# A change to a kernel

A Trainium2 kernel in raw Bass. Each change is traced through the code before it is run; then its result is given, and at the end why.

## The inputs

From the reference program:

~~~python
kernel_name = 'mk_xattn_ffn_d1_seqx_r2_2a2aad'
~~~

The reference program's inputs, by name, type and shape:

~~~text
x: float32 [4, 2048, 512]
ctx_1024: float32 [4, 128, 512]
mask_BxS2_bf1: bool [4, 128]
L0_xattn_Wq: float32 [512, 1024]
L0_xattn_bq: float32 [1024]
L0_xattn_Wk: float32 [512, 1024]
L0_xattn_bk: float32 [1024]
L0_xattn_Wv: float32 [512, 1024]
L0_xattn_bv: float32 [1024]
L0_xattn_Wo: float32 [1024, 512]
L0_xattn_bo: float32 [512]
L0_ffn_W_r: float32 [512, 512]
L0_ffn_W_k: float32 [512, 512]
L0_ffn_W_v: float32 [512, 512]
L0_ffn_mu_r: float32 [512]
L0_ffn_mu_k: float32 [512]
~~~

## The kernel

This version passes the check below. Parts that the changes do not touch are left out, as marked.

~~~python
import numpy as np
import concourse.bass as bass
from concourse import mybir
from contextlib import ExitStack
F32, F32R, U8 = mybir.dt.float32, mybir.dt.float32r, mybir.dt.uint8
ALU, ACT, AX = mybir.AluOpType, mybir.ActivationFunctionType, mybir.AxisListType
P = 128
B, S, D = 4, 2048, 512
KEYS, HEADS, DH = 128, 16, 64
HD = HEADS * DH
DC = D // P
PAIRS = HEADS // 2
TOK = 256
TT = TOK // P
TPB = S // TOK
TILES = B * TPB
# ... lines 17 to 22 left out
ONE = 1
# ... lines 24 to 27 left out
def norm_stages(nc, t):
# ... lines 29 to 32 left out
    st = small[:, 0:6, :].rearrange("p a b -> p (a b)").rearrange("p (j s) -> p j s", j=TT)
    mv = small[:, 6:8, :]
    ve, y0, ya, rstd, nmr = (small[:, i, :] for i in range(8, 13))
    def statistics(dve, n):
        dve.wait_ge(xa_in, 16 * n + 16)
        for j in range(TT):
            nc.vector.bn_stats(st[:, j, :], xa[:, j, :]).then_inc(stats, 1)
        dve.drain()
        for j in range(TT):
            nc.vector.bn_aggr(mv[:, j, :], st[:, j, :]).then_inc(stats, 1)
        dve.wait_ge(stats, 2 * TT * n + 2 * TT)
        nc.vector.tensor_scalar(ve, mv[:, :, 1], EPS, None, ALU.add).then_inc(var_ready, 1)
# ... lines 45 to 49 left out
    def rstd_newton(dve, n):
        dve.wait_ge(ln_y0, 2 * n + 2)
        dve.wait_ge(xn_ready, TT * n)
# ... lines 53 to 56 left out
        nc.vector.tensor_scalar(ya, ya, -0.5, 1.5, ALU.mult, ALU.add).then_inc(newton, 1)
# ... lines 58 to 68 left out
def part1(nc, t, d):
    with ExitStack() as ctx:
# ... lines 71 to 77 left out
        ctxn = sb("ctxn", [P, B, D])
        c_h, c_l = sb("c_h", [P, DC, B * KEYS], F32R), sb("c_l", [P, DC, B * KEYS], F32R)
        kout_h, kout_l = sb("kout_h", [P, 4, B * KEYS], F32R), sb("kout_l", [P, 4, B * KEYS], F32R)
# ... lines 81 to 85 left out
        mask8 = sb("mask8", [P, B, KEYS], U8)
        mask = kout_h[:, 3, :].bitcast(F32).rearrange("p (b k) -> p b k", b=B)
        sel = kout_l[:, 3, :].bitcast(F32).rearrange("p (b k) -> p b k", b=B)
        diag, ranked = (v32[:, i, :].rearrange("p (b k) -> p b k", b=B) for i in range(2))
        of_batch = sb("of_batch", [P, 4, B])
# ... lines 91 to 93 left out
        small_in, mask_in, ctx_in = sem("small_in"), sem("mask_in"), sem("ctx_in")
        raw_in = [sem(f"raw_in{i}") for i in range(3)]
        w_hi, wlo_pool, wlo_dve = sem("w_hi"), sem("wlo_pool"), sem("wlo_dve")
        dve_step = sem("p1_dve_step")
        sel_ready = sem("sel_ready")
        ctx_t, c_hi, c_lo = sem("ctx_t"), sem("c_hi"), sem("c_lo")
        k_mm, k_hi, k_lo = sem("k_mm"), sem("k_hi"), sem("k_lo")
        v_mm, v_f, v_hi, v_lo = sem("v_mm"), sem("v_f"), sem("v_hi"), sem("v_lo")
        kv_out = [sem(f"kv_out{i}") for i in range(4)]
        statistics, rsqrt_seed, rstd_newton, normalise = norm_stages(nc, t)
        jobs = []
        for w, th, tl in ((d["Wk"], wk_h, wk_l), (d["Wv"], wv_h, wv_l), (d["Wq"], t["wq_h"], t["wq_l"])):
            v = w.rearrange("(c p) n -> p c n", p=P)
            for i in range(2):
                n = slice(512 * i, 512 * i + 512)
                jobs.append((v[:, :, n], th[:, :, n], tl[:, :, n]))
        v = d["Wo"].rearrange("(c p) n -> p c n", p=P)
        jobs += [(v[:, 4 * i:4 * i + 4, :], t["wo_h"][:, 4 * i:4 * i + 4, :], t["wo_l"][:, 4 * i:4 * i + 4, :]) for i in range(2)]
        def raw_ready(eng, i):
            eng.wait_ge(raw_in[i % 3], 16 * (i // 3 + 1))
        with nc.Block() as block:
            @block.sync
            def _(sp):
                sp.dma_start(mask8[:, :, :], d["mask"].partition_broadcast(P)).then_inc(mask_in, 16)
                sp.dma_start(ident[:, :], d["ident"]).then_inc(mask_in, 16)
                sp.dma_start(ramp[:, :], d["ramp"]).then_inc(mask_in, 16)
                sp.dma_start(ramp_col[:, :], d["ramp_col"]).then_inc(mask_in, 16)
                sp.dma_start(ctxn[:, :, :], d["ctx"].rearrange("b k d -> k b d")).then_inc(ctx_in, 16)
                sp.wait_ge(filled, 2)
                for i, m in enumerate((kout_h, kout_l)):
                    sp.dma_start(d["fill"][i:i + 1, :], m[0:1, 0:2, :].bitcast(F32).rearrange("p a n -> p (a n)")).then_inc(fill_out, 16)
                x_t = d["x"].rearrange("(n j p) d -> n p j d", p=P, j=TT)
                for i, (src, _, _) in enumerate(jobs):
                    if i >= 3:
                        sp.wait_ge(wlo_pool, i - 2)
                        sp.wait_ge(wlo_dve, i - 2)
                    sp.dma_start(raw[i % 3], src).then_inc(raw_in[i % 3], 16)
                    if i == 1:
                        sp.dma_start(bk_col[:, :], d["bk"].rearrange("(c p) -> p c", p=P), allow_slow_non_contiguous=True).then_inc(small_in, 16)
                        sp.dma_start(t["bq_col"][:, :], d["bq"].rearrange("(c p) -> p c", p=P), allow_slow_non_contiguous=True).then_inc(small_in, 16)
                        sp.dma_start(t["bo_row"][:, :], d["bo"].partition_broadcast(P)).then_inc(small_in, 16)
                    if i == 4:
                        sp.wait_ge(ctx_t, DC)
                        sp.dma_start(bv_row, d["bv"].partition_broadcast(P)).then_inc(bv_in, 16)
                    if i == 2:
                        sp.dma_start(t["xa"], x_t[0]).then_inc(t["xa_in"], 16)
                sp.wait_ge(t["xn_ready"], TT)
                sp.dma_start(t["xa"], x_t[1]).then_inc(t["xa_in"], 16)
                sp.wait_ge(small_in, 48)
            @block.scalar
            def _(act):
                nc.scalar.preload_act_table_set("natural_log_exp_and_others")
                def weight_hi(i):
                    raw_ready(act, i)
                    nc.scalar.activation(jobs[i][1], raw[i % 3], ACT.Identity).then_inc(w_hi, 1)
                def store(parts, at_h, at_l, i, hi, lo):
                    act.wait_ge(lo, i + 1)
                    act.wait_ge(hi, i + 1)
                    act.dma_start(parts[0][at_h], kout_h[:, i % 4, :].bitcast(F32)).then_inc(kv_out[i % 4], 16)
                    act.dma_start(parts[1][at_l], kout_l[:, i % 4, :].bitcast(F32)).then_inc(kv_out[i % 4], 16)
                def store_keys(c):
                    at = (slice(None), c, slice(None))
                    store((d["k_h"], d["k_l"]), at, at, c, k_hi, k_lo)
                def store_values(i):
                    half, b = i // B, i % B
                    at = (slice(None), b, slice(half * 512, half * 512 + 512))
                    store((d["v_h"], d["v_l"]), at, at, i, v_hi, v_lo)
                weight_hi(0)
                for c in range(DC):
                    act.wait_ge(ctx_t, c + 1)
                    nc.scalar.activation(c_h[:, c, :], ps[4 + c][:, :], ACT.Identity).then_inc(c_hi, 1)
                weight_hi(1)
                rsqrt_seed(act, 0)
                weight_hi(2)
                for j in range(TT):
                    normalise(act, 0, j)
                act.wait_ge(small_in, 48)
                act.wait_ge(fill_out, 32)
                for c in range(PAIRS):
                    act.wait_ge(k_mm, c + 1)
                    if c >= 4:
                        act.wait_ge(kv_out[c % 4], 32)
                    nc.scalar.activation(kout_h[:, c % 4, :], ps[c % 4][:, :], ACT.Identity,
                                         bias=bk_col[:, c:c + 1]).then_inc(k_hi, 1)
                    if c:
                        store_keys(c - 1)
                    if c in (1, 4, 6):
                        weight_hi({1: 3, 4: 4, 6: 5}[c])
                store_keys(PAIRS - 1)
                for i in range(2 * B):
                    act.wait_ge(v_f, i + 1)
                    act.wait_ge(kv_out[i % 4], 32 * (PAIRS // 4 + i // 4))
                    nc.scalar.activation(kout_h[:, i % 4, :], v32[:, i % 2, :], ACT.Identity).then_inc(v_hi, 1)
                    if i:
                        store_values(i - 1)
                    if i in (1, 3):
                        weight_hi(6 + i // 2)
                store_values(2 * B - 1)
                for i in range(4):
                    act.wait_ge(kv_out[i], 32 * (PAIRS + 2 * B) // 4)
            @block.gpsimd
            def _(pool):
                nc.gpsimd.memset(kout_h[:, 0:2, :].bitcast(F32), 0.0).then_inc(filled, 1)
                nc.gpsimd.memset(kout_l[:, 0:2, :].bitcast(F32), 1.0).then_inc(filled, 1)
                for i, (_, th, tl) in enumerate(jobs):
                    pool.wait_ge(w_hi, i + 1)
                    nc.gpsimd.tensor_tensor(tl[:, 0:2, :], raw[i % 3][:, 0:2, :], th[:, 0:2, :], ALU.subtract).then_inc(wlo_pool, 1)
            @block.vector
            def _(dve):
                steps = [0]
                def chained(ins):
                    steps[0] += 1
                    ins.then_inc(dve_step, 1)
                    dve.wait_ge(dve_step, steps[0])
                bcast = lambda x: x.unsqueeze(1).broadcast_to([P, B, KEYS])
                dve.wait_ge(mask_in, 64)
                chained(nc.vector.tensor_copy(mask[:, :, :], mask8[:, :, :]))
                chained(nc.vector.tensor_tensor(diag[:, :, :], mask[:, :, :], bcast(ident[:, :]), ALU.mult))
                chained(nc.vector.tensor_tensor(ranked[:, :, :], mask[:, :, :], bcast(ramp[:, :]), ALU.mult))
                chained(nc.vector.tensor_reduce(best[:, :], ranked[:, :, :], axis=AX.X, op=ALU.max))
                chained(nc.vector.tensor_reduce(mcol[:, :], diag[:, :, :], axis=AX.X, op=ALU.add))
                chained(nc.vector.tensor_scalar(first[:, :], best[:, :], ramp_col[:, 0:1], None, ALU.is_equal))
                chained(nc.vector.tensor_tensor(first[:, :], first[:, :], mcol[:, :], ALU.mult))
                chained(nc.vector.tensor_scalar(nfirst[:, :], first[:, :], -1.0, None, ALU.mult))
                for b in range(B):
                    chained(nc.vector.tensor_scalar(ranked[:, b, :], mask[:, b, :], nfirst[:, b:b + 1], first[:, b:b + 1], ALU.mult, ALU.add))
                nc.vector.tensor_tensor(sel[:, :, :], ranked[:, :, :], diag[:, :, :], ALU.add).then_inc(sel_ready, 1)
# ... lines 221 to 236 left out
                for c in range(PAIRS):
                    dve.wait_ge(k_hi, c + 1)
                    if c >= 4:
                        dve.wait_ge(kv_out[c % 4], 32)
                    nc.vector.scalar_tensor_tensor(kout_l[:, c % 4, :], ps[c % 4][:, :], bk_col[:, c:c + 1],
                                                   kout_h[:, c % 4, :], ALU.add, ALU.subtract).then_inc(k_lo, 1)
                    if c in (2, 5, 7):
                        weight_lo(3 + c // 3)
                def value_lo(i):
                    dve.wait_ge(v_hi, i + 1)
                    nc.vector.tensor_tensor(kout_l[:, i % 4, :], v32[:, i % 2, :], kout_h[:, i % 4, :], ALU.subtract).then_inc(v_lo, 1)
                dve.wait_ge(bv_in, 16)
                for i in range(2 * B):
                    half = i // B
                    dve.wait_ge(v_mm, i + 1)
                    if i >= 2:
                        dve.wait_ge(v_lo, i - 1)
                    nc.vector.tensor_tensor(v32[:, i % 2, :], ps[i % 4][:, :], bv_row[:, half * 512:half * 512 + 512], ALU.add).then_inc(v_f, 1)
# ... lines 255 to 258 left out
                value_lo(2 * B - 1)
            @block.tensor
            def _(pe):
                pe.wait_ge(ctx_in, 16)
                pe.wait_ge(sel_ready, 1)
                for c in range(DC):
                    for b in range(B):
# ... lines 266 to 269 left out
                for c in range(PAIRS):
# ... lines 271 to 273 left out
                    if c >= 4:
                        pe.wait_ge(k_lo, c - 3)
# ... lines 276 to 279 left out
                for i in range(2 * B):
                    half, b = i // B, i % B
                    n, key = slice(half * 512, half * 512 + 512), slice(b * KEYS, (b + 1) * KEYS)
                    if b == 0:
                        pe.wait_ge(wlo_pool, 3 + half)
                        pe.wait_ge(wlo_dve, 3 + half)
                    if i < 4:
                        pe.wait_ge(k_lo, PAIRS - 3 + i)
# ... lines 288 to 293 left out
def part2(nc, t, d):
    with ExitStack() as ctx:
# ... lines 296 to 318 left out
        nmax, nmax_t = sb("nmax", [P, TT, HEADS]), sb("nmax_t", [PAIRS, 2, TOK], F32R)
        xr = sb("xr", [P, TT, D])
# ... lines 321 to 323 left out
        pq, px, py = [bank("pq0"), bank("pq1")], [bank("px0"), bank("px1")], [bank("py0"), bank("py1")]
# ... lines 325 to 328 left out
        xr_in, m_in, x1_out = sem("xr_in"), sem("m_in"), sem("x1_out")
# ... lines 330 to 334 left out
        oh_done, ol_done, xb_done = sem("oh_done"), sem("ol_done"), sem("xb_done")
        y_mm, y_read, x1_done = sem("y_mm"), sem("y_read"), sem("x1_done")
        AHEAD = 2
        x_t = d["x"].rearrange("(n j p) d -> n p j d", p=P, j=TT)
        x1_t = d["x1"].rearrange("(n j p) d -> n p j d", p=P, j=TT)
        def steps(eng, step):
            step(0, 0, 0, first=True, opens=True)
            with eng.Fori(0, B - 1) as b:
# ... lines 343 to 347 left out
            with eng.Fori(0, (TPB - 4) // 2) as i:
                step(i * 2 + (B - 1) * TPB + 1, B - 1, 1)
                step(i * 2 + (B - 1) * TPB + 2, B - 1, 0)
            step(TILES - 3, B - 1, 1, third_next=False)
            step(TILES - 2, B - 1, 0, third_next=False, after_next=False)
            step(TILES - 1, B - 1, 1, third_next=False, after_next=False, next_tile=False)
# ... lines 354 to 358 left out
        HALF = [slice(0, PAIRS // 2), slice(PAIRS // 2, PAIRS)]
        with nc.Block() as block:
            @block.sync
            def _(sp):
                def key_slice(part, b, r, half):
                    return d[part][r, HALF[half], bass.ts(b, KEYS)]
                def load_kg(b, half):
                    for h in range(2):
                        r = slice(h * DH, (h + 1) * DH)
                        sp.dma_start(kg[r, HALF[half], h, :].bitcast(F32), key_slice("k_h", b, r, half)).then_inc(kg_in[half], 16)
                def load_k(b, half):
                    for h in range(2):
                        r, p = slice(h * DH, (h + 1) * DH), HALF[half]
                        sp.dma_start(kz_h[r, p, h, :].bitcast(F32), key_slice("k_h", b, r, half)).then_inc(k_in[half], 16)
                        sp.dma_start(kz_l[r, p, h, :].bitcast(F32), key_slice("k_l", b, r, half)).then_inc(k_in[half], 16)
                        sp.dma_start(kb[0:DH, p, h, :].bitcast(F32), key_slice("k_h", b, r, half)).then_inc(k_in[half], 16)
                def load_v(b, half):
                    for part, to in (("v_h", v1_h), ("v_l", vz_l)):
                        src = d[part][:, bass.ts(b, 1), :].rearrange("p o (c h e) -> p (o c) h e", h=2, e=DH)
                        for h in range(2):
                            sp.dma_start(to[:, HALF[half], h, h * DH:(h + 1) * DH].bitcast(F32),
                                         src[:, HALF[half], h, :]).then_inc(v_in[half], 16)
                def load_x(n, to, s):
                    sp.dma_start(to[:, :, :], x_t[n]).then_inc(s, 16)
                def max_row(n, half):
                    sp.wait_ge(maxt_done, 2 * n + half + 1)
                    sp.dma_start(q_l[DH:DH + 1, half * PAIRS:(half + 1) * PAIRS, :].bitcast(F32),
                                 nmax_t[:, half, :].bitcast(F32)).then_inc(m_in, 16)
                sp.dma_start(mb[:, 0:1], t["mask_bias"][:, 0:1]).then_inc(mb_in[0], 16)
                for half in range(2):
                    load_kg(0, half)
# ... lines 390 to 393 left out
                for half in HALF:
                    sp.dma_start(kb[DH:DH + 1, half, :, :].bitcast(F32),
                                 d["fill"][1:2, :].rearrange("o (c h k) -> o c h k", c=PAIRS // 2, h=2)).then_inc(const_in, 16)
                for half in range(2):
                    load_k(0, half)
                for half in range(2):
                    load_v(0, half)
                sp.wait_ge(xn_ready, 2 * TT)
                load_x(2, xa, xa_in)
                max_row(0, 0)
                def store(R):
                    sp.wait_ge(x1_done, TT * R + TT + ONE)
                    sp.dma_start(x1_t[R], xr[:, :, :]).then_inc(x1_out, 16)
                def step(T, b, odd, switch=False, opens=False, third_next=True, after_next=True, next_tile=True, first=False):
                    if opens:
                        sp.wait_ge(exp_done, PAIRS * T + AHEAD)
                        sp.dma_start(mb[:, 1:2], t["mask_bias"][:, bass.ts(b, 1)]).then_inc(mb_in[1], 16)
                    if switch:
                        sp.wait_ge(g_mm, PAIRS * T + PAIRS // 2)
                        load_kg(b + 1, 0)
                    if not first:
                        sp.wait_ge(x1_out, T * 16)
                        load_x(T - 1, xr, xr_in)
                    max_row(T, 1)
                    if switch:
                        sp.wait_ge(g_mm, PAIRS * T + PAIRS)
                        load_kg(b + 1, 1)
                    if third_next:
                        sp.wait_ge(xn_ready, TT * T + 3 * TT)
                        load_x(T + 3, xa, xa_in)
                    if not next_tile:
                        sp.wait_ge(g_mm, PAIRS * TILES)
                        sp.wait_ge(q_mm, PAIRS * TILES)
                        sp.wait_ge(xt_done, 2 * TILES)
                        x1_first = d["x1"].rearrange("(n j p) d -> n p j d", p=P, j=T3)[0]
                        sp.dma_start(t["rows"][:, :, :], x1_first).then_inc(next_in, 16)
                        for i, w in enumerate(("W_k", "W_r", "W_v")):
                            sp.dma_start(t["wraw"][:, i, :].rearrange("p (c n) -> p c n", c=DC),
                                         d[w].rearrange("(c p) n -> p c n", p=P)).then_inc(next_in, 16)
                    if switch:
                        sp.wait_ge(s_mm, PAIRS * T + PAIRS // 2)
                        load_k(b + 1, 0)
                        sp.dma_start(mb[:, 0:1], t["mask_bias"][:, bass.ts(b + 1, 1)]).then_inc(mb_in[0], 16)
                        sp.wait_ge(pv_mm, PAIRS * T + PAIRS // 2 + AHEAD)
                        load_v(b + 1, 0)
                    if next_tile:
                        max_row(T + 1, 0)
                    if switch:
                        sp.wait_ge(s_mm, PAIRS * T + PAIRS)
                        load_k(b + 1, 1)
                    if not first:
                        store(T - 1)
                    if switch:
                        sp.wait_ge(pv_mm, PAIRS * T + PAIRS + AHEAD)
                        load_v(b + 1, 1)
                steps(sp, step)
                sp.wait_ge(x1_out, TILES * 16)
                load_x(TILES - 1, xr, xr_in)
                store(TILES - 1)
                sp.wait_ge(x1_out, TILES * 16 + 16)
                sp.wait_ge(next_in, 64)
            @block.tensor
            def _(pe):
                def transposes(n, k, bank=pg):
                    if k == 0:
                        pe.wait_ge(xn_ready, TT * n + TT)
                    for c in (2 * k, 2 * k + 1):
                        for j in range(TT):
                            at = (c % 2) * TOK + j * P
                            last = nc.tensor.transpose(bank[:, at:at + P], xn[:, j, c * P:(c + 1) * P], ident[:, :])
                    last.then_inc(xt_done, 1)
                def query(n, p, odd):
                    if p == 0:
                        pe.wait_ge(xl_done, 2 * n + 2)
                    if not (type(n) is int and n == 0 and p < 2):
                        pe.wait_ge(ql_done, PAIRS * n + p - 1)
                    w = slice(p * P, (p + 1) * P)
                    for k in range(DC):
                        last = split_passes(nc, pq[p % 2][:, 0:TOK], t["wq_h"][:, k, w], t["wq_l"][:, k, w],
                                            x_h[:, odd, k, :], x_l[:, odd, k, :], k == 0, k == DC - 1)
                    last.then_inc(q_mm, 1)
                def guard(n, p, batches=None):
                    if batches is not None and p % (PAIRS // 2) == 0:
                        pe.wait_ge(kg_in[p // (PAIRS // 2)], 16 * KG * batches)
                    pe.wait_ge(max_done, PAIRS * n + p)
                    pe.wait_ge(qh_done, PAIRS * n + p + 1)
                    for j in range(TT):
                        last = nc.tensor.matmul(pg[:, j * TOK:(j + 1) * TOK], q_h[:, p, j * P:(j + 1) * P],
                                                kg[:, p, :, :].rearrange("p h k -> p (h k)"), start=True, stop=True)
                    last.then_inc(g_mm, 1)
                def max_transpose(n, half, bank=pg):
                    for j in range(TT):
                        last = nc.tensor.transpose(bank[0:PAIRS, j * P:(j + 1) * P],
                                                   nmax[:, j, half * PAIRS:(half + 1) * PAIRS], ident[:, :])
                    last.then_inc(maxt_mm, 1)
                def scores(T, p, b):
                    if p % (PAIRS // 2) == 0:
                        half = p // (PAIRS // 2)
                        pe.wait_ge(m_in, 32 * T + 16 * half + 16)
                        pe.wait_ge(k_in[half], 16 * KK * b + 16 * KK)
                    pe.wait_ge(exp_done, PAIRS * T + p + AHEAD)
                    for h in range(2):
                        out = psc[:, h * TOK:(h + 1) * TOK]
                        nc.tensor.matmul(out, kz_h[:, p, h, :], q_h[:, p, :], start=True, stop=False)
                        nc.tensor.matmul(out, kz_l[:, p, h, :], q_h[:, p, :], start=False, stop=False)
                        last = nc.tensor.matmul(out, kb[:, p, h, :], q_l[:, 2 * p + h, :], start=False, stop=True)
                    last.then_inc(s_mm, 1)
                def values(T, p, b):
                    if p % (PAIRS // 2) == 0:
                        pe.wait_ge(v_in[p // (PAIRS // 2)], 16 * VV * b + 16 * VV)
                    pe.wait_ge(o_done, PAIRS * T + p - 2 + 1 + AHEAD)
                    pe.wait_ge(el_done, PAIRS * T + p + 1)
                    for h in range(2):
                        out, col = px[p % 2][:, h * TOK:(h + 1) * TOK], slice(h * TOK, (h + 1) * TOK)
                        last = split_passes(nc, out, v1_h[:, p, h, :], vz_l[:, p, h, :],
                                            e_h[:, p % 2, col], e_l[:, p % 2, col], True, True)
                    last.then_inc(pv_mm, 1)
                def output(R, c):
                    if c == 0:
                        pe.wait_ge(y_read, TT * R + ONE)
                    pe.wait_ge(ol_done, PAIRS * R + c + 1 + AHEAD)
                    for j in range(TT):
                        w = slice(j * P, (j + 1) * P)
                        last = split_passes(nc, py[j][:, :], o_h[:, c, w], o_l[:, c, w],
                                            t["wo_h"][:, c, :], t["wo_l"][:, c, :], c == 0, c == PAIRS - 1)
                        if c == PAIRS - 1:
                            last.then_inc(y_mm, 1)
# ... lines 521 to 537 left out
                for k in range(2):
                    transposes(0, k, py[k])
# ... lines 540 to 573 left out
                values(TILES - 1, PAIRS - 1, None)
                for c in range(PAIRS):
                    output(TILES - 1, c)
            @block.scalar
            def _(act):
                nc.scalar.preload_act_table_set("natural_log_exp_and_others")
                act.sem_inc(exp_done, AHEAD)
                act.sem_inc(inv0_done, ONE)
                def x_hi(n, k, odd, bank=pg):
                    if not (type(n) is int and n < 3):
                        act.wait_ge(x1_done, TT * (n - 3) + ONE)
# ... lines 585 to 593 left out
                def max_hi(n, half, bank=pg):
                    act.wait_ge(maxt_mm, 2 * n + half + 1)
                    nc.scalar.activation(nmax_t[:, half, :], bank[0:PAIRS, 0:TOK], ACT.Identity).then_inc(maxt_done, 1)
# ... lines 597 to 604 left out
                def sum_inverse_seed(T, p):
                    act.wait_ge(inv0_done, PAIRS * T + p + ONE)
                    act.wait_ge(pv_mm, PAIRS * T + p + 1 + AHEAD)
                    nc.scalar.activation(lnz[DH:P, :], px[p % 2][DH:P, 0:TOK], ACT.Ln)
                    nc.scalar.activation(lnz[0:DH, :], px[p % 2][0:DH, TOK:2 * TOK], ACT.Ln).then_inc(lnz_done, 1)
                    act.wait_ge(lnz_done, PAIRS * T + p + 1)
                    act.wait_ge(o_done, PAIRS * T + p - 2 + 1 + AHEAD)
                    nc.scalar.activation(inv0[:, p % 2, :], lnz[:, :], ACT.Exp, scale=-1.0).then_inc(inv0_done, 1)
                def o_hi(T, p):
                    act.wait_ge(o_done, PAIRS * T + p + 1 + AHEAD)
                    nc.scalar.activation(o_h[:, p, :], o32[:, p % 2, :], ACT.Identity).then_inc(oh_done, 1)
                def y_copy(R, last=False):
                    act.wait_ge(x1_done, TT * R + ONE)
                    act.wait_ge(xl_done, 2 * TILES if last else 2 * R + 8)
                    for j in range(TT):
                        act.wait_ge(y_mm, TT * R + j + 1)
                        nc.scalar.activation(stage[:, j, :], py[j][:, :], ACT.Identity).then_inc(y_read, 1)
                for k in range(2):
                    x_hi(0, k, 0, py[k])
                for p in range(PAIRS):
                    q_hi(0, p)
                    if p == 0:
                        rsqrt_seed(act, 1)
                    if p == 1:
                        normalise(act, 1, 0)
                        normalise(act, 1, 1)
                    if p in (4, 5):
                        x_hi(1, p - 4, 1, px[p - 4])
                max_hi(0, 0, psc)
                rsqrt_seed(act, 2)
                def step(T, b, odd, switch=False, opens=False, third_next=True, after_next=True, next_tile=True, first=False):
                    for p in range(PAIRS):
                        for at in behind(T, p, 2, first):
                            sum_inverse_seed(*at)
                        exponentials(T, p, b, 0 if opens else 1)
                        if p == 1:
                            max_hi(T, 1)
                        if p == 5 and next_tile:
                            max_hi(T + 1, 0)
                        if after_next and p in (4, 6):
                            x_hi(T + 2, p // 2 - 2, odd)
                        if p == PAIRS - 1 and not first:
                            y_copy(T - 1, not after_next)
                        if third_next and p == PAIRS - 1:
                            rsqrt_seed(act, T + 3)
                        if next_tile:
                            q_hi(T + 1, p)
                        for at in behind(T, p, 3, first):
                            o_hi(*at)
                        if after_next and p in (1, 2):
                            normalise(act, T + 2, p - 1)
                steps(act, step)
                for p in (PAIRS - 2, PAIRS - 1):
# ... lines 658 to 664 stand in the diff
                def e_lo(T, p):
                    pool.wait_ge(exp_done, PAIRS * T + p + 1 + AHEAD)
                    nc.gpsimd.tensor_tensor(e_l[:, p % 2, :], e32[:, p % 2, :], e_h[:, p % 2, :], ALU.subtract).then_inc(el_done, 1)
                def o_lo(T, p):
                    pool.wait_ge(oh_done, PAIRS * T + p + 1)
                    nc.gpsimd.tensor_tensor(o_l[:, p, :], o32[:, p % 2, :], o_h[:, p, :], ALU.subtract).then_inc(ol_done, 1)
                def x_lo(n, k, odd):
                    pool.wait_ge(xh_done, 2 * n + k + 1)
                    nc.gpsimd.tensor_tensor(x_l[:, odd, 2 * k:2 * k + 2, :].rearrange("p c n -> p (c n)"), stage[:, k, :],
                                            x_h[:, odd, 2 * k:2 * k + 2, :].rearrange("p c n -> p (c n)"), ALU.subtract).then_inc(xl_done, 1)
                def residual(R):
                    pool.wait_ge(xb_done, R + 1)
                    for j in range(TT):
                        pool.wait_ge(y_read, TT * R + j + 1 + ONE)
                        nc.gpsimd.tensor_tensor(xr[:, j, :], stage[:, j, :], xr[:, j, :], ALU.add).then_inc(x1_done, 1)
                def add_bo(R):
                    pool.wait_ge(xr_in, 16 * R + 16)
                    nc.gpsimd.tensor_tensor(xr[:, :, :], xr[:, :, :], t["bo_row"][:, :].unsqueeze(1).broadcast_to([P, TT, D]),
                                            ALU.add).then_inc(xb_done, 1)
                x_lo(0, 0, 0)
                x_lo(0, 1, 0)
                for m, value in ((v1_h, 1.0), (vz_l, 0.0)):
                    nc.gpsimd.memset(m[:, :, 0, DH:P].bitcast(F32), value)
                    nc.gpsimd.memset(m[:, :, 1, 0:DH].bitcast(F32), value).then_inc(v_set, 1)
                x_lo(1, 0, 1)
                x_lo(1, 1, 1)
                def step(T, b, odd, switch=False, opens=False, third_next=True, after_next=True, next_tile=True, first=False):
                    for p in range(PAIRS):
                        e_lo(T, p)
                        for at in behind(T, p, 3, first):
                            o_lo(*at)
                        if after_next and p in (4, 6):
                            x_lo(T + 2, (p - 4) // 2, odd)
                        if p == 3 and not first:
                            add_bo(T - 1)
                        if p == PAIRS - 1 and not first:
                            residual(T - 1)
                steps(pool, step)
# ... lines 703 to 709 stand in the diff
                nc.vector.memset(kg[DH:P, :, 0, :].bitcast(F32), 0.0).then_inc(kg_set, 1)
                dve.sem_inc(pv_mm, AHEAD)
                dve.sem_inc(o_done, AHEAD)
                dve.sem_inc(x1_done, ONE)
                dve.sem_inc(y_read, ONE)
                dve.sem_inc(x1_out, 16)
                def q_lo(n, p):
                    dve.wait_ge(qh_done, PAIRS * n + p + 1)
                    for h in range(2):
                        r = slice(h * DH, (h + 1) * DH)
                        last = nc.vector.scalar_tensor_tensor(q_l[0:DH, 2 * p + h, :], pq[p % 2][r, 0:TOK],
                                                              t["bq_col"][r, p:p + 1], q_h[r, p, :], ALU.add, ALU.subtract)
                    last.then_inc(ql_done, 1)
                def maxima(n, p):
                    dve.wait_ge(g_mm, PAIRS * n + p + 1)
                    nc.vector.tensor_reduce(nmax[:, :, 2 * p:2 * p + 2],
                                            pg[:, :].rearrange("p (j h k) -> p j h k", j=TT, h=2),
                                            axis=AX.X, op=ALU.max, negate=True).then_inc(max_done, 1)
                def divide(T, p):
                    g = PAIRS * T + p
                    dve.wait_ge(inv0_done, g + 1 + ONE)
                    dve.wait_ge(ol_done, g - 2 + 1 + AHEAD)
                    nc.vector.tensor_tensor(res0[DH:P, :], px[p % 2][DH:P, 0:TOK], inv0[DH:P, p % 2, :], ALU.mult)
                    nc.vector.tensor_tensor(res0[0:DH, :], px[p % 2][0:DH, TOK:2 * TOK], inv0[0:DH, p % 2, :], ALU.mult).then_inc(norm_step, 1)
                    dve.wait_ge(norm_step, 2 * g + 1)
                    nc.vector.scalar_tensor_tensor(ninv[:, :], res0[:, :], 2.0, inv0[:, p % 2, :],
                                                   ALU.subtract, ALU.mult).then_inc(norm_step, 1)
                    dve.wait_ge(norm_step, 2 * g + 2)
                    nc.vector.scalar_tensor_tensor(o32[0:DH, p % 2, :], px[p % 2][0:DH, 0:TOK], -1.0, ninv[DH:P, :],
                                                   ALU.mult, ALU.mult)
                    nc.vector.scalar_tensor_tensor(o32[DH:P, p % 2, :], px[p % 2][DH:P, TOK:2 * TOK], -1.0, ninv[0:DH, :],
                                                   ALU.mult, ALU.mult).then_inc(o_done, 1)
                statistics(dve, 1)
                for p in range(PAIRS):
                    if p == 1:
                        rstd_newton(dve, 1)
                    q_lo(0, p)
                    if p:
                        maxima(0, p - 1)
                statistics(dve, 2)
                def step(T, b, odd, switch=False, opens=False, third_next=True, after_next=True, next_tile=True, first=False):
                    for p in range(PAIRS):
                        if p == 0:
                            maxima(T, PAIRS - 1)
                        for at in behind(T, p, 2, first):
                            divide(*at)
                        if next_tile:
                            q_lo(T + 1, p)
                        if p and next_tile:
                            maxima(T + 1, p - 1)
                        if third_next and p == 6:
                            statistics(dve, T + 3)
                        if after_next and p == 0:
                            rstd_newton(dve, T + 2)
                steps(dve, step)
                divide(TILES - 1, PAIRS - 2)
                divide(TILES - 1, PAIRS - 1)
def part3(nc, t, d):
    with ExitStack() as ctx:
        def sb(name, shape, dt=F32):
            return ctx.enter_context(nc.sbuf_tensor(name, shape, dt))
        def sem(name):
            return ctx.enter_context(nc.semaphore(name))
        def bank(name):
            return ctx.enter_context(nc.psum_tensor(name, [P, 512], F32))
        W = ("W_k", "W_r", "W_v")
        w_h = {w: sb(f"{w}_h", [P, DC, D], F32R) for w in W}
        w_l = {w: sb(f"{w}_l", [P, DC, D], F32R) for w in W}
        wraw = t["wraw"][:, :, :].rearrange("p w (c n) -> p w c n", c=DC)
        ident = t["ident"]
        mu = {"r": sb("mu_r", [P, DC]), "k": sb("mu_k", [P, DC])}
        st, mv = sb("st3", [P, T3, 6]), sb("mv3", [P, T3, 2])
        ve, y0, ya, rstd, nmr, power = (sb(n, [P, T3]) for n in ("ve3", "y3", "ya3", "rstd3", "nmr3", "power"))
        x1 = [t["rows"]] + [sb(f"x1_{i}", [P, T3, D]) for i in range(1, TPB3)]
        xn = sb("xn3", [P, T3, D])
        xt = sb("xt", [P, DC, 1 + N3])
        dx = sb("dx", [P, DC, N3])
        mix = sb("mix", [P, 2, N3])
        m_h = {"r": sb("mr_h", [P, DC, N3], F32R), "k": sb("mk_h", [P, DC, N3], F32R)}
        m_l = {"r": sb("mr_l", [P, DC, N3], F32R), "k": sb("mk_l", [P, DC, N3], F32R)}
        rl, a32 = sb("rl", [P, 2, N3]), sb("a32", [P, 2, N3])
        a_h, a_l = sb("a_h", [P, DC, N3], F32R), sb("a_l", [P, DC, N3], F32R)
        gate = sb("gate", [P, T3, D])
        res = sb("res", [P, T3, D])
        pt, pk, pr = [bank("pt0"), bank("pt1")], [bank("pk0"), bank("pk1")], [bank(f"pr{i}") for i in range(4)]
        wbanks = pk + pr + pr + pt
        mu_in = sem("mu_in")
        wt_mm, wh_done, wl_done = sem("wt_mm"), sem("wh_done"), sem("wl_done")
        stats, var_ready, y0_done, newton, rstd_done, power_set = (sem(n) for n in (
            "stats3", "var3_ready", "y03_done", "newton3", "rstd3_done", "power_set"))
        x1_in = [sem(f"x1_in{i}") for i in range(TPB3)]
        xn_done, xt_mm, xt_cp, carry, dx_done = sem("xn3_done"), sem("xt_mm"), sem("xt_cp"), sem("carry"), sem("dx_done")
        mix_done, mh_done, ml_done = sem("mix_done"), sem("mh_done"), sem("ml_done")
        k_mm, rl_done, ah_done, a32_done, al_done = sem("k3_mm"), sem("rl_done"), sem("ah_done"), sem("a32_done"), sem("al_done")
        r_mm, gate_done, v_mm, gv_done, res_done, out_st = sem("r3_mm"), sem("gate_done"), sem("v3_mm"), sem("gv_done"), sem("res_done"), sem("out_st")
        x1_t = d["x1"].rearrange("(n j p) d -> n p j d", p=P, j=T3)
        out_t = d["out"].rearrange("(n j p) d -> n p j d", p=P, j=T3)
        LAST = B * TPB3 - 1
        def steps(eng, step):
            with eng.Fori(0, B - 1) as b:
                for i in range(TPB3):
                    step(b * TPB3 + i, i)
            for i in range(TPB3):
                step((B - 1) * TPB3 + i, i)
        with nc.Block() as block:
            @block.sync
            def _(sp):
                sp.dma_start(mu["r"][:, :], d["mu_r"].rearrange("(c p) -> p c", p=P), allow_slow_non_contiguous=True).then_inc(mu_in, 16)
                sp.dma_start(mu["k"][:, :], d["mu_k"].rearrange("(c p) -> p c", p=P), allow_slow_non_contiguous=True).then_inc(mu_in, 16)
                for i in (1, 2):
                    sp.dma_start(x1[i][:, :, :], x1_t[i]).then_inc(x1_in[i], 16)
                def step(n, i):
                    if not (type(n) is int and n + 3 > LAST):
                        sp.wait_ge(res_done, n * T3 + ONE)
                        sp.dma_start(x1[(i + 3) % TPB3][:, :, :], x1_t[n + 3]).then_inc(x1_in[(i + 3) % TPB3], 16)
                    sp.wait_ge(res_done, n * T3 + T3 + ONE)
# ... lines 826 to 829 left out
            def _(pe):
# ... lines 831 to 856 left out
                def step(n, i):
# ... lines 858 to 866 left out
                    for j in range(T3):
                        if j == 0:
                            pe.wait_ge(gv_done, T3 * n + ONE)
# ... lines 870 to 872 left out
                        w = slice(j * P, (j + 1) * P)
# ... lines 874 to 879 left out
                    for j in range(T3):
# ... lines 881 to 883 left out
                        w = slice(j * P, (j + 1) * P)
# ... lines 885 to 890 left out
            def _(act):
# ... lines 892 to 907 left out
                def mix_hi(n, which):
                    name = "kr"[which]
                    for c in range(DC):
                        at = 2 * DC * n + DC * which + c
                        act.wait_ge(mix_done, at + 1)
# ... lines 913 to 943 left out
            def _(pool):
# ... lines 945 to 957 left out
                def step(n, i):
# ... lines 959 to 962 left out
                    for j in range(T3):
                        pool.wait_ge(gv_done, T3 * n + j + 1 + ONE)
                        nc.gpsimd.tensor_tensor(res[:, j, :], res[:, j, :], x1[i][:, j, :], ALU.add).then_inc(res_done, 1)
                steps(pool, step)
            @block.vector
            def _(dve):
                dve.sem_inc(al_done, 2)
                dve.sem_inc(res_done, ONE)
                dve.sem_inc(gv_done, ONE)
                dve.sem_inc(out_st, 16)
                dve.sem_inc(x1_in[0], 16)
                def statistics(n, buf):
# ... lines 975 to 982 left out
                    nc.vector.tensor_scalar(ve[:, :], mv[:, :, 1], EPS, None, ALU.add).then_inc(var_ready, 1)
                def rstd_newton(n):
# ... lines 985 to 989 left out
                    nc.vector.tensor_scalar(ya[:, :], ya[:, :], -0.5, 1.5, ALU.mult, ALU.add).then_inc(newton, 1)
# ... lines 991 to 1009 left out
                def mixes(n, which):
# ... lines 1011 to 1015 left out
                    def lo(c):
                        at = 2 * DC * n + DC * which + c
                        dve.wait_ge(mh_done, at + 1)
                        nc.vector.tensor_tensor(m_l[name][:, c, :], mix[:, c % 2, :], m_h[name][:, c, :], ALU.subtract).then_inc(ml_done, 1)
                    for c in range(DC):
                        if which == 0:
                            dve.wait_ge(dx_done, DC * n + c + 1)
                        if c >= 2:
                            lo(c - 2)
                        if not (type(n) is int and n == 0 and which == 0 and c < 2):
                            dve.wait_ge(ml_done, 2 * DC * n + DC * which + c - 1)
                        nc.vector.scalar_tensor_tensor(mix[:, c % 2, :], dx[:, c, :], mu[name][:, c:c + 1], xt[:, c, 0:N3],
                                                       ALU.mult, ALU.add).then_inc(mix_done, 1)
                    lo(DC - 2)
                    lo(DC - 1)
# ... lines 1031 to 1060 left out
def build(nc, x, ctx, mask, Wq, bq, Wk, bk, Wv, bv, Wo, bo, W_r, W_k, W_v, mu_r, mu_k, ident, ramp, ramp_col, out):
# ... lines 1062 to 1064 left out
    d["x1"] = nc.dram_tensor("x1_scratch", [B * S, D], F32).ap()
    d["fill"] = nc.dram_tensor("fill_scratch", [2, 2 * 512], F32).ap()
    for n in ("k_h", "k_l"):
        d[n] = nc.dram_tensor(f"{n}_scratch", [P, PAIRS, B * KEYS], F32).ap()
    for n in ("v_h", "v_l"):
        d[n] = nc.dram_tensor(f"{n}_scratch", [P, B, HD], F32).ap()
    with ExitStack() as c:
        def sb(name, shape, dt=F32):
            return c.enter_context(nc.sbuf_tensor(name, shape, dt))
        t = dict(ident=sb("ident", [P, P]), rows=sb("rows", [P, T3, D]),
                 small=sb("small", [P, 14, TT]))
        t["wraw_at"] = -(-nc.sbuf_base // 32) * 32
        t["wraw"] = sb("wraw", [P, 3, DC * D])
        t["xa"], t["xn"] = t["rows"][:, 0:TT, :], t["rows"][:, TT:2 * TT, :]
        for n in ("xa_in", "xt_done", "stats", "var_ready", "ln_y0", "newton", "rstd_step", "rstd_ready", "xn_ready"):
            t[n] = c.enter_context(nc.semaphore(n))
        with ExitStack() as c2:
            def sb2(name, shape, dt=F32):
                return c2.enter_context(nc.sbuf_tensor(name, shape, dt))
            t.update(wq_h=sb2("wq_h", [P, DC, HD], F32R), wq_l=sb2("wq_l", [P, DC, HD], F32R),
                     wo_h=sb2("wo_h", [P, PAIRS, D], F32R), wo_l=sb2("wo_l", [P, PAIRS, D], F32R),
                     bq_col=sb2("bq_col", [P, PAIRS]), bo_row=sb2("bo_row", [P, D]), mask_bias=sb2("mask_bias", [P, B]))
# ... lines 1087 to 1091 left out
def kernel(**inputs):
# ... lines 1093 to 1102 left out
    args.append(nc.dram_tensor("out_0_dram", (B, S, D), F32, kind="ExternalOutput").ap())
# ... lines 1104 to 1106 left out
~~~

## The check

Each version is built for the chip and then run in the instruction-level simulator with its race detector on. The run must end, and the outputs must be finite and agree with the reference within bounds. A version can fail by a data race, a semaphore race, a deadlock, NaN or inf, wrong values, a read of memory that it has not written, or a refusal by the build. The simulator fills memory that was never written with NaN and refuses most reads of bytes that still belong to an earlier tile.

## Change 1, to the kernel above

~~~diff
--- before.py
+++ after.py
@@ -658,7 +658,6 @@
                     sum_inverse_seed(TILES - 1, p)
                     o_hi(TILES - 1, p - 1)
                 o_hi(TILES - 1, PAIRS - 1)
-                y_copy(TILES - 1, True)
             @block.gpsimd
             def _(pool):
                 pool.sem_inc(ol_done, AHEAD)
@@ -703,7 +702,6 @@
                 for p in range(PAIRS - 3, PAIRS):
                     o_lo(TILES - 1, p)
                 add_bo(TILES - 1)
-                residual(TILES - 1)
             @block.vector
             def _(dve):
                 nc.vector.memset(kg[0:DH, :, 1, :].bitcast(F32), 0.0)
~~~

### Trace

1. Hunk 1, end of part 2's scalar block: removes `y_copy(TILES - 1, True)`, which waits on `x1_done`, `xl_done` and `y_mm`, reads PSUM banks `py[0]` and `py[1]`, writes `stage`, and increments `y_read` TT times.
 Hunk 2, end of part 2's gpsimd block: removes `residual(TILES - 1)`, which waits on `xb_done` and `y_read`, reads `stage` and `xr`, writes `xr`, and increments `x1_done` TT times. `add_bo(TILES - 1)` stays.

2. Constants: `TOK = 256`, so `TT = 2`; `TPB = 2048 // 256 = 8`; `TILES = 4 * 8 = 32`; `ONE = 1`. The last tile is R = 31.

3. Who increments `y_read`? The printed lines are `dve.sem_inc(y_read, ONE)` and the `y_copy` activation, `.then_inc(y_read, 1)`. Calls to `y_copy` in the scalar step are `y_copy(T - 1, not after_next)` under `p == PAIRS - 1 and not first`. Step T = 0 is `first=True`, so it makes no call. T = 1 copies R = 0, a middle trip T = 16 copies R = 15, and T = 31 copies R = 30. After the change `y_read` ends at 1 + 2 * 31 = 63, where it was 65.

4. Who increments `x1_done`? The printed lines are `dve.sem_inc(x1_done, ONE)` and the `residual` add, `.then_inc(x1_done, 1)`. In the gpsimd step `residual(T - 1)` runs for T = 1 to 31, which is R = 0 to 30. The final value is 1 + 2 * 31 = 63, where it was 65.

5. Does anything wait for more than 63 on `x1_done`? After `steps(sp, step)` the sync block has `sp.wait_ge(x1_out, TILES * 16)`, `load_x(TILES - 1, xr, xr_in)` and `store(TILES - 1)`, and then two more waits. In `store`, `sp.wait_ge(x1_done, TT * R + TT + ONE)` with R = 31 is 62 + 2 + 1 = 65. Is the preceding wait met? `x1_out` starts at 16 by `dve.sem_inc(x1_out, 16)`, and stores of R = 0 to 30 add 31 * 16 = 496, giving 512 = 32 * 16. It is met, so the load issues and the sync queue then stands at 65 against a final 63.

6. Could the missing two counts come from elsewhere? `x1_done` is created inside part 2 by `sem("x1_done")`, and it is not among the semaphores that `build` puts in `t`. In the diff's context around the removed line, gpsimd has `add_bo(TILES - 1)` and then the vector block begins, so no later gpsimd increment follows. The vector block prints its end, `divide(TILES - 1, PAIRS - 1)`, with no increment of `x1_done`. The tensor tail is `values` and `output`, which increment `pv_mm` and `y_mm`. The scalar tail now ends at `o_hi(TILES - 1, PAIRS - 1)`. No supplier appears.

7. Would any other engine stop earlier? `output(31, 0)` waits `pe.wait_ge(y_read, TT * R + ONE)` = 63, and 63 is reached by `y_copy(30)`. Its `ol_done` waits are fed by `o_lo` on gpsimd, which stays. `add_bo(31)` waits `xr_in` at 16 * 31 + 16 = 512; loads of tiles 0 to 30 plus the final one give 32 * 16 = 512, so it is met. Tensor, scalar, vector and gpsimd all reach the end of their streams.

8. Does a race come first among the removed waits? `y_copy(31)` was the last reader of `py` and a writer of `stage`; removing accesses leaves fewer conflicts inside part 2. `add_bo(31)` still waits for the load into `xr`, and the final store that would read `xr` is never issued. Part 3 has its own `with nc.Block() as block`, and sync cannot leave part 2's block, since its wait of 65 sits before the end. Whether the block boundary joins all engines is builder behaviour; nevertheless sync's part 3 stream, which loads `x1[1]` and `x1[2]`, comes after the stuck wait in program order, so completion is impossible either way.

9. Could the race detector object to a semaphore earlier? The remaining waits and increments are unchanged in order, with only the last two increments of each of two semaphores gone. No new setter and no new clear appears.

10. Weighing: wrong or missing x1 rows for tile 31 would require the store to go out, and it does not. The wait for `x1_done` at 65 with only 63 ever posted holds on every schedule, so the forecast is a hang with the sync queue in `store(TILES - 1)`.

Verdict before the run: it deadlocks (chance of passing: 2 in 100).

### Result

The version deadlocked.

~~~text
DeadlockException: Deadlock detected!
simulate(): machine quiescent with 5 timeline(s) still parked — deadlock:
  The program has branches, so an instruction said to be still to come may never run.
  Core 0: SP is stuck at I-1064 (DMACopy, kernel.py:406): x1_done (Sem174) is 63 and must be >= 65. Everything found on this core that adds to it has run; DVE I-7615 (EventSemaphore, just before kernel.py:39) is the last in program order.
  Core 0: ACT is stuck at I-9586 (EventSemaphore, just before kernel.py:890): barrier_Pool_Activation_PE_DVE_SP_release (Sem97) is 0 and must be >= 1. PL I-9595 (EventSemaphore, just before kernel.py:951) would add 4, but comes 1 instruction after I-9594, where PL is stuck; 1 more instruction would add to it.
  Core 0: DVE is stuck at I-9590 (EventSemaphore, just after kernel.py:738): barrier_Pool_Activation_PE_DVE_SP_release (Sem97) is 0 and must be >= 1. PL I-9595 (EventSemaphore, just before kernel.py:951) would add 4, but comes 1 instruction after I-9594, where PL is stuck; 1 more instruction would add to it.
  Core 0: PE is stuck at I-9588 (EventSemaphore, just before kernel.py:835): barrier_Pool_Activation_PE_DVE_SP_release (Sem97) is 0 and must be >= 1. PL I-9595 (EventSemaphore, just before kernel.py:951) would add 4, but comes 1 instruction after I-9594, where PL is stuck; 1 more instruction would add to it.
  ... the rest is left out
~~~

## Trying a fix

Step 5 found this: `SP` at I-1064 is the DMA of `store(TILES - 1)`, whose `x1_done` wait needs 65 and has 63. The missing two belong to the deleted `residual(TILES - 1)`; a repair must supply its sums too. The other printed timelines await the barrier.

~~~diff
--- before.py
+++ after.py
@@ -763,4 +763,8 @@
                 divide(TILES - 1, PAIRS - 2)
                 divide(TILES - 1, PAIRS - 1)
+                dve.wait_ge(xb_done, TILES)
+                for j in range(TT):
+                    dve.wait_ge(y_mm, TT * (TILES - 1) + j + 1)
+                    nc.vector.tensor_tensor(xr[:, j, :], py[j][:, :], xr[:, j, :], ALU.add).then_inc(x1_done, 1)
 def part3(nc, t, d):
     with ExitStack() as ctx:
~~~

The vector engine adds `py[j]` straight into `xr`, so both deleted calls stay deleted and `x1_done` reaches 65. `xb_done` at 32 orders the adds after `add_bo(31)`, hence after the load and the earlier waits on `x1_done`; `y_mm` at 63 and 64 covers the finished banks. Each add has one PSUM input. The remaining risk is an unprinted use of these semaphores, which seems small. Chance of passing: 93 in 100.

The patched version passed the check.

The pass confirms that `x1_done` reaches 65 and that the last tile's sums agree with the reference; the patched version was not run on a chip. The patch cures the fault: the vector engine supplies the missing sums and posts their increments. Both deleted calls stay deleted, and each wait added guards data that the adds read. The final residual moves from gpsimd to the vector queue, after its last `divide`. No printed place shows the same slip.

## Why change 1 failed

A wait above the total of all the increments that are ever posted never passes. That rule comes from the code and the message. Before the change `residual(TILES - 1)` posted the last pair on `x1_done`, once `y_copy(TILES - 1, True)` had raised `y_read`. A chip would hang too (not run), since the Trainium skill's page on debugging hangs names unsatisfiable semaphore waits as a cause.

The trace in hindsight. The forecast was right. Steps 4 and 5 decided it by setting the final count against the last store's wait. Their count rests on T running from 1 to 31, while part of the body of `steps` is left out; the message confirms it for `x1_done`. Step 5's other claim, that the wait for `x1_out` at 512 is met, is settled by SP being stuck on the later wait. The closing words of step 7, "reach the end of their streams", hold for part 2 alone: over the whole program all five timelines are still parked. Step 8 left the block boundary open; the message shows a barrier there. The patched version bears out that the missing sums and increments were the whole fault, since supplying them was enough to pass.

To carry over. When a change removes increments of a semaphore, add up the increments that remain and compare the total with the largest wait left on that semaphore, here the last store's.
